# A change to a kernel

A Trainium2 kernel in Tile. Each change is traced through the code before it is run; then its result is given, and at the end why.

## The inputs

The reference program's inputs, by name, type and shape:

~~~text
L0_attn_x: float32 [2, 2048, 512]
L0_attn_q_w: float32 [512, 512]
L0_attn_k_w: float32 [32, 512]
L0_attn_v_w: float32 [32, 512]
L0_attn_o_w: float32 [512, 512]
L0_ffn_router_logits: float32 [512, 8]
L0_ffn_gating_einsum: float32 [8, 2, 512, 512]
L0_ffn_linear: float32 [8, 512, 512]
L0_ffn_per_expert_scale: float32 [8]
L0_ffn_router_scale: float32 [512]
L1_attn_W_in: float32 [512, 1536]
L1_attn_b_in: float32 [1536]
L1_attn_W_out: float32 [512, 512]
L1_attn_b_out: float32 [512]
L1_attn_gamma: float32 [512]
L1_attn_beta: float32 [512]
L1_ffn_gate_w: float32 [1408, 512]
L1_ffn_up_w: float32 [1408, 512]
L1_ffn_down_w: float32 [512, 1408]
L1_ffn_gate_s: float32 [1408]
L1_ffn_up_s: float32 [1408]
L1_ffn_down_s: float32 [512]
~~~

## The kernel

This version passes the check below. Parts that the changes do not touch are left out, as marked.

~~~python
import math
from contextlib import ExitStack
import concourse.bass as bass
import concourse.tile as tile
from concourse import bass_isa, mybir
from concourse._compat import with_exitstack
F32 = mybir.dt.float32
F16 = mybir.dt.float16
I32 = mybir.dt.int32
AF = mybir.ActivationFunctionType
ALU = mybir.AluOpType
AX = mybir.AxisListType
PSUM = bass.MemoryType.PSUM
DRAM = bass.MemoryType.DRAM
PE = mybir.EngineType.PE
P = 128
B = 2
S = 2048
D = 512
KC = D // P
NT = B * S // P
TB = S // P
NB = S // 512
E = 8
LT = 32
WS = 64.0
EPS = 1e-5
TRASH = B * S
H = 16
HD = D // H
NG = 4
SCALE = 1.0 / math.sqrt(HD)
OFF = 60.0
LIM = 55
CR = 16.0
PESUM = 2
DSUM = 1280
I = 1408
KI = I // P
RD = 128
NBIG = 2
NACC = 4
PROD = ((0, 0), (0, 1), (1, 0))
STEP = -1.0
class Ctx:
    pass
def setup(ctx, tc, C):
    nc = tc.nc
    C.nc, C.tc = nc, tc
    C.const = ctx.enter_context(tc.tile_pool(name="const", bufs=1))
    C.psum = ctx.enter_context(tc.tile_pool(name="psum", bufs=1, space=PSUM))
    C.dram = ctx.enter_context(tc.tile_pool(name="dram", bufs=1, space=DRAM))
    c = C.const
    with tc.tile_pool(name="setup", bufs=1) as tp:
        ri = tp.tile([P, 256], I32, name="ri")
        nc.gpsimd.iota(ri, [[1, 256]], base=0, channel_multiplier=0)
        C.iota = c.tile([P, 256], F16, name="iota")
        nc.vector.tensor_copy(C.iota, ri)
        di = tp.tile([P, P], I32, name="di")
        nc.gpsimd.iota(di, [[1, P]], base=0, channel_multiplier=-1)
        df = tp.tile([P, P], F32, name="df")
        nc.vector.tensor_copy(df, di)
        C.ident = c.tile([P, P], F16, name="ident")
        nc.vector.tensor_scalar(C.ident, df, 0.0, None, ALU.is_equal)
        C.tri = c.tile([P, P], F16, name="tri")
        nc.vector.tensor_scalar(C.tri, df, 0.0, None, ALU.is_gt)
        C.ones = c.tile([P, P], F16, name="ones")
        nc.gpsimd.memset(C.ones, 1.0)
        pi = tp.tile([P, 1], I32, name="pi")
        nc.gpsimd.iota(pi, [[0, 1]], base=0, channel_multiplier=1)
        C.pid = c.tile([P, 1], F32, name="pid")
        nc.vector.tensor_copy(C.pid, pi)
        C.mhalf = c.tile([P, 32], F32, name="mhalf")
        nc.gpsimd.memset(C.mhalf, -0.5)
        C.ptrash = c.tile([P, 1], F32, name="ptrash")
        nc.vector.tensor_scalar(C.ptrash, C.pid, float(TRASH), None, ALU.add)
def big(C, name, shape=None, dtype=F32):
    return C.psum.tile(shape or [P, 2, 512], dtype, tag="big", bufs=NBIG, name=name)
def acc(C, name, shape=None, dtype=F32):
    return C.psum.tile(shape or [P, 512], dtype, tag="acc", bufs=NACC, name=name)
def rsqrt(C, out, v, eps):
    nc = C.nc
    nc.gpsimd.tensor_scalar(out, v, eps, None, ALU.add)
    nc.gpsimd.tensor_tensor(out, out, C.mhalf[:, 0 : out.shape[-1]], ALU.pow)
def split(C, hi, lo, src):
    nc = C.nc
    nc.scalar.copy(hi, src)
    nc.vector.tensor_tensor(lo, src, hi, ALU.subtract)
def split_scaled(C, hi, lo, src, scale):
    nc = C.nc
    nc.scalar.activation(hi, src, AF.Copy, scale=scale)
    nc.vector.scalar_tensor_tensor(lo, src, scale, hi, ALU.mult, ALU.subtract)
def ln_stats(C, wk, x, mv):
    st = wk.tile([P, 6], F32, name="bnst", bufs=4)
    C.nc.vector.bn_stats(st, x)
    C.nc.vector.bn_aggr(mv, st)
def ln_split(C, wk, x, xs, mv=None, r=None, tag="xn", bufs=2):
    nc = C.nc
    if mv is None:
        mv = wk.tile([P, 2], F32, name="lnmv", bufs=4)
        r = wk.tile([P, 1], F32, name="lnr", bufs=4)
    ln_stats(C, wk, x, mv)
    rsqrt(C, r, mv[:, 1:2], EPS)
    xn = wk.tile([P, D], F32, name="xn", tag=tag, bufs=bufs)
    nc.vector.tensor_scalar(xn, x, mv[:, 0:1], r, ALU.subtract, ALU.mult)
    split(C, xs[:, 0:D], xs[:, D:], xn)
def turn(C, dst, src):
    nc = C.nc
    ps = acc(C, "tps", [P, 8, P], F16)
    for k in range(8):
        nc.tensor.transpose(ps[:, k, :], src[:, k * P : (k + 1) * P], C.ident)
    nc.scalar.copy(dst, ps)
def mm(C, ps, pairs, lo=0, hi=None):
    n = len(pairs)
    for i in range(lo, n if hi is None else hi):
        C.nc.tensor.matmul(ps, pairs[i][0], pairs[i][1], start=(i == 0), stop=(i == n - 1))
def mm_steps(C, ps, pairs, step=4, cost=0.216):
    n = len(pairs)
    for i in range(0, n, step):
        mm(C, ps, pairs, i, min(n, i + step))
        yield cost * (min(n, i + step) - i)
def run_all(gen):
    for _ in gen:
        pass
class Filler:
    def __init__(self):
        self.gens = []
        self.credit = 0.0
    def add(self, gen):
        self.gens.append(gen)
    def step(self, rate):
        self.credit = min(self.credit + rate, 2 * rate + 1.0)
        live = list(self.gens)
        while live and self.credit > 0:
            g = live.pop(0)
            try:
# ... lines 137 to 144 left out
    def flush(self):
        while self.gens:
            self.step(100.0)
def flat(a):
    return a.rearrange("p j n -> p (j n)")
def tile_rows(a, t):
    return a[t * P : (t + 1) * P, :]
class Moe:
    G = 8
    def __init__(self, C, rp, wk, acc_dram, xn_dram, cw_dram, rlogit, rscale, pes, moe_g, moe_l):
        self.C = C
# ... lines 156 to 158 left out
        self.rp, self.wk = rp, wk
        rl = rp.tile([P, KC, E], F32, name="rl")
        nc.scalar.dma_start(rl, rlogit.rearrange("(k p) e -> p k e", p=P))
        rs = rp.tile([P, KC], F32, name="rs")
        nc.scalar.dma_start(rs, rscale)
        self.rw = rp.tile([P, KC, 2 * E], F16, name="rw")
        r2 = rp.tile([P, KC, E], F32, name="r2")
# ... lines 166 to 169 left out
        self.pes = rp.tile([P, E], F32, name="pes")
        nc.scalar.dma_start(self.pes, pes)
        self.L = rp.tile([P, NT, E], F32, name="L")
        self.mv = rp.tile([P, NT, 2], F32, name="mv")
        self.rstd = rp.tile([P, NT], F32, name="rstd")
        self.base = rp.tile([P, E], F32, name="base")
        nc.vector.memset(self.base, 0.0)
        self.cols = [rp.tile([P, NT], F32, name=f"col{i}") for i in range(2)]
        self.los = [rp.tile([P, NT], F32, name=f"lo{i}") for i in range(2)]
        self.cw = rp.tile([P, NT, E], F32, name="cw")
        ei = rp.tile([P, E], I32, name="ei")
        nc.gpsimd.iota(ei, [[1, E]], base=0, channel_multiplier=0)
        self.ef = rp.tile([P, 1, E], F32, name="ef")
        nc.vector.tensor_copy(self.ef[:, 0, :], ei)
        self.lt = rp.tile([P, 512], F32, name="lt")
    def tile_ln(self, t, x):
        xs = self.wk.tile([P, 2 * D], F16, name="xs", bufs=3)
        ln_split(self.C, self.wk, x, xs, self.mv[:, t, :], self.rstd[:, t : t + 1])
        self.C.nc.sync.dma_start(tile_rows(self.xnD, t), xs)
        return xs
    def tile_turn(self, xs):
        xT = self.wk.tile([P, 8, P], F16, name="xT", bufs=2)
        turn(self.C, xT, xs)
        return xT
    def tile_logits(self, t, xT):
        C = self.C
        nc = C.nc
        ps = acc(C, "lps")
        for k in range(KC):
            nc.tensor.matmul(ps[:, 0 : 2 * E], xT[:, k, :], self.rw[:, k, :], start=(k == 0), stop=False)
        for k in range(KC):
            nc.tensor.matmul(ps[:, 0:E], xT[:, KC + k, :], self.rw[:, k, 0:E], start=False, stop=(k == KC - 1))
        nc.vector.tensor_reduce(
            self.L[:, t, :], ps[:, 0 : 2 * E].rearrange("p (two e) -> p e two", two=2), AX.X, ALU.add
        )
    def group(self, g):
        C = self.C
        nc = C.nc
        wk = self.wk
        G = self.G
        sl = slice(g * G, (g + 1) * G)
        L = self.L[:, sl, :]
        def small(name, w=1, dt=F32):
            return wk.tile([P, G, w], dt, name=name)
        def bc(a):
            return a.broadcast_to([P, G, E])
        V = nc.vector
# ... lines 217 to 247 left out
        ihf = ih.rearrange("p g e -> p (g e)")
        nc.tensor.matmul(pc[:, 0, :, :].rearrange("p g e -> p (g e)"), C.tri, ihf, start=True, stop=True)
        nc.tensor.matmul(pc[:, 1, :, :].rearrange("p g e -> p (g e)"), C.ones, ihf, start=True, stop=True)
        pre = wk.tile([P, G + 1, E], F32, name="pre")
        V.tensor_copy(pre[:, 0, :], self.base)
# ... lines 253 to 290 left out
    def lists(self, g, pool_share=True):
        C = self.C
        nc = C.nc
        V = nc.vector
        wk = self.wk
        G = self.G
        lps = acc(C, "listps", [P, 512])
        n = 2 * G
        for k in range(n):
            t, i = g * G + k // 2, k % 2
            X = nc.gpsimd if pool_share else V
            ol = wk.tile([P, P], F16, name="ol", bufs=4)
            V.tensor_scalar(ol, C.iota[:, 0:P], self.los[i][:, t : t + 1], None, ALU.is_equal)
            oc = wk.tile([P, 2, 256], F16, name="oc", bufs=4)
            X.tensor_scalar(oc[:, 0, :], C.iota, self.cols[i][:, t : t + 1], C.pid, ALU.is_equal, ALU.mult)
            X.tensor_scalar(oc[:, 1, :], C.iota, self.cols[i][:, t : t + 1], float(t + 1), ALU.is_equal, ALU.mult)
            nc.tensor.matmul(lps, ol, oc.rearrange("p a b -> p (a b)"), start=(k == 0), stop=(k == n - 1))
            if k % 4 == 3 and k < n - 1:
                yield 0.9
        if g == 0:
# ... lines 311 to 314 left out
    def finish(self):
        C = self.C
        V = C.nc.vector
# ... lines 318 to 321 left out
        val = rp.tile([P, n], F32, name="val")
        V.tensor_scalar(val, lt[:, n:], 0.0, None, ALU.is_gt)
        tt = rp.tile([P, n], F32, name="tt")
        V.scalar_tensor_tensor(tt, lt[:, n:], 1.0, val, ALU.subtract, ALU.mult)
        row = rp.tile([P, n], F32, name="row")
        V.scalar_tensor_tensor(row, tt, float(P), lt[:, 0:n], ALU.mult, ALU.add)
        self.gidx = rp.tile([P, n], I32, name="gidx")
        V.tensor_copy(self.gidx, row)
        row2 = rp.tile([P, n], F32, name="row2")
        V.scalar_tensor_tensor(row2, lt[:, 0:n], float(NT), tt, ALU.mult, ALU.add)
        self.cidx = rp.tile([P, n], I32, name="cidx")
# ... lines 333 to 336 left out
        nt = rp.tile([P, E], I32, name="nt")
        V.tensor_scalar(nt, self.base, float(P - 1), None, ALU.add)
        self.ntile = rp.tile([P, E], I32, name="ntile")
        V.tensor_scalar(self.ntile, nt, 7, None, ALU.arith_shift_right)
        self.sidx = rp.tile([P, n], I32, name="sidx")
        V.tensor_copy(self.sidx, row)
    def weights(self, e):
        C = self.C
        nc = C.nc
        wp, sp = self.wp, self.sp
        wg = wp.tile([P, 2, KC, 2 * D], F16, name="wg")
        wl = wp.tile([P, 2, KC, D], F16, name="wl")
        for k in range(KC):
            st = sp.tile([P, 2 * D], F32, name="st")
            nc.sync.dma_start(st, self.g[e, k * P : (k + 1) * P, :])
            split_scaled(C, wg[:, 0, k, :], wg[:, 1, k, :], st, WS)
        for k in range(0, KC, 2):
            st = sp.tile([P, 2, D], F32, name="st")
            nc.sync.dma_start(st, self.l[e, k * P : (k + 2) * P, :].rearrange("(k p) f -> p k f", p=P))
            split_scaled(C, wl[:, 0, k : k + 2, :], wl[:, 1, k : k + 2, :], st, WS)
        return wg, wl
    def gather(self, gi, ci):
        nc = self.C.nc
        G = self.wk2.tile([P, 2 * D], F16, name="G", bufs=8)
        nc.gpsimd.indirect_dma_start(G[:, :], None, self.xnD[:, :], bass.IndirectOffsetOnAxis(ap=gi, axis=0))
        cw = self.wk2.tile([P, E], F32, name="cwg", bufs=20)
        nc.gpsimd.indirect_dma_start(cw[:, :], None, self.cwD[:, :], bass.IndirectOffsetOnAxis(ap=ci, axis=0))
        return G, cw
    def load(self, e, col, n):
        xT = self.wk2.tile([P, 8, n * P], F16, name="xTe" if n > 1 else "xTt", bufs=4 if n > 1 else 2)
        gs = [self.gather(self.gidx[:, c : c + 1], self.cidx[:, c : c + 1]) for c in range(col, col + n)]
        return xT, [g[0] for g in gs], [g[1][:, e : e + 1] for g in gs], [self.sidx[:, c : c + 1] for c in range(col, col + n)]
    def turn(self, c, j):
        turn(self.C, c[0][:, :, j * P : (j + 1) * P], c[1][j])
    def gateup(self, w, xT, n):
        C = self.C
        nc = C.nc
        wg = w[0]
        N = n * P
        sfx = "" if n == 4 else "t"
        hT = self.wk2.tile([P, 2, KC, N], F16, name="hT" + sfx)
        for m in range(KC):
# ... lines 379 to 382 left out
            ge = self.wk2.tile([P, N], F32, name="ge" + sfx)
            nc.scalar.activation(ge, pg[:, 0, 0:N], AF.Gelu_apprx_tanh, scale=1.0 / WS)
            h = self.wk2.tile([P, N], F32, name="h" + sfx)
# ... lines 386 to 388 left out
    def down(self, w, hT, c, j):
        C = self.C
        nc = C.nc
        wl = w[1]
        py = acc(C, "py")
        mm(C, py, [(hT[:, a, k, j * P : (j + 1) * P], wl[:, b, k, :]) for k in range(KC) for a, b in PROD])
        y = self.wk2.tile([P, D], F32, name="y", bufs=4)
        nc.vector.tensor_scalar(y, py, c[2][j], 1.0 / (WS * WS), ALU.mult, ALU.mult)
        nc.gpsimd.indirect_dma_start(
            self.accD[:, :], bass.IndirectOffsetOnAxis(ap=c[3][j], axis=0), y[:, :], None, compute_op=ALU.add
        )
    def single(self, w, c):
        self.down(w, self.gateup(w, c[0], 1), c, 0)
    def experts(self, wp, sp, w0=None, extra=None):
        C = self.C
        nc, tc = C.nc, C.tc
        self.wp, self.sp = wp, sp
        with tc.tile_pool(name="moek", bufs=2, reuse_waits="tile") as self.wk2:
            def fetch(e):
                w = w0 if e == 0 and w0 else self.weights(e)
                return w, self.load(e, e * LT, 4), self.load(e, e * LT + 4, 4), self.load(e, e * LT + 8, 1)
            nxt = fetch(0)
            for j in range(4):
                self.turn(nxt[1], j)
            for e in range(E):
                w, c0, c1, t8 = nxt
                n = nc.values_load(self.ntile[0:1, e : e + 1], min_val=0, max_val=LT)
                h0 = self.gateup(w, c0[0], 4)
# ... lines 417 to 420 left out
                if e + 1 < E:
                    nxt = fetch(e + 1)
                if extra:
                    extra(e)
                h1 = self.gateup(w, c1[0], 4)
                for j in range(4):
                    self.down(w, h0, c0, j)
                    if e + 1 < E:
                        self.turn(nxt[1], j)
                for j in range(4):
                    self.down(w, h1, c1, j)
                    if e + 1 < E:
                        self.turn(nxt[2], j)
                if e + 1 < E:
                    self.turn(nxt[3], 0)
                with tc.If(n > 8):
                    self.single(w, t8)
                with tc.If(n > 9):
                    with tc.For_i(9, n, 1) as i:
                        idx = []
                        for name, src in (("gi", self.gidx), ("ci", self.cidx), ("si", self.sidx)):
                            t = self.wk2.tile([P, 1], I32, name=name)
                            nc.vector.tensor_copy(t, src[:, bass.ds(e * LT + i, 1)])
                            idx.append(t[:, :])
                        xT = self.wk2.tile([P, 8, P], F16, name="xTt", bufs=2)
# ... lines 446 to 449 left out
def load_split(C, pool, sp, src, k, n, name):
    nc = C.nc
    w = pool.tile([P, 2, k, n], F16, name=name)
    for i in range(k):
        st = sp.tile([P, n], F32, name="lst", tag="Pt", bufs=3)
        nc.sync.dma_start(st, tile_rows(src, i))
        split_scaled(C, w[:, 0, i, :], w[:, 1, i, :], st, WS)
    return w
class Attn:
    def __init__(self, C, pool, wk, accA, qD, cD, sD, rD, wq, wk3, wkv, wo, hsel):
        self.C = C
        nc = C.nc
        self.accA, self.qD, self.cD, self.sD, self.rD = accA, qD, cD, sD, rD
        self.pool, self.wk = pool, wk
        p = pool
        self.wk3 = load_split(C, p, wk, wk3, KC, 3 * HD, "wk3")
        self.wkv = load_split(C, p, wk, wkv, KC, 2 * HD, "wkv")
        self.wq = load_split(C, p, wk, wq, KC, D, "wq")
        self.wo = load_split(C, p, wk, wo, KC, D, "wo")
        self.ob = p.tile([P, NG, H], F16, name="ob")
        obf = p.tile([P, NG, H], F32, name="obf")
        nc.sync.dma_start(obf, hsel)
        nc.vector.tensor_copy(self.ob, obf)
        self.ones32 = p.tile([P, HD], F32, name="ones32")
        nc.gpsimd.memset(self.ones32, 1.0)
        self.qs = [p.tile([P, H, 512], F16, name=f"qs{i}") for i in range(2)]
        for i in range(2):
            nc.gpsimd.memset(self.qs[i][96:128, :, :], 0.0)
        self.ks = [p.tile([P, S], F16, name=f"ks{i}") for i in range(2)]
        for i in range(2):
            nc.gpsimd.memset(self.ks[i][96:128, :], CR)
        self.V = [p.tile([P, TB, HD], F32, name=f"V{i}") for i in range(2)]
        self.kn = p.tile([P, TB], F32, name="kn")
        self.n2 = p.tile([H, S], F16, name="n2")
        self.aT = {}
    def kv_ln(self, b, qb):
        C = self.C
        out = []
        for j in range(4):
            x = self.wk.tile([P, D], F32, name="ax", bufs=2)
            C.nc.sync.dma_start(x, tile_rows(self.accA, b * TB + qb * 4 + j))
            xs = self.wk.tile([P, 2 * D], F16, name="axs", bufs=4)
            ln_split(C, self.wk, x, xs)
            out.append(xs)
            yield STEP
        self.xs = out
    def kv_turn(self, b, qb):
        xT = self.pool.tile([P, 8, 512], F16, name="axT", tag="axT", bufs=2)
        for j, xs in enumerate(self.xs):
            turn(self.C, xT[:, :, j * P : (j + 1) * P], xs)
            yield 0.45
        self.xT = xT
    def kv_mm(self, b, qb):
        C = self.C
        nc = C.nc
        wk = self.wk
        xT = self.xT
        pk = acc(C, "pk")
        yield from mm_steps(C, pk[0:96, :], [(self.wk3[:, a, k, :], xT[:, x * KC + k, :]) for k in range(KC) for a, x in PROD])
        ks = self.ks[b]
        sl = slice(qb * 512, (qb + 1) * 512)
        kh = wk.tile([96, 512], F16, name="kh")
        nc.scalar.activation(kh, pk[0:96, :], AF.Copy, scale=1.0 / WS)
        nc.vector.tensor_copy(ks[0:32, sl], kh[0:32, :])
        nc.vector.tensor_copy(ks[64:96, sl], kh[64:96, :])
        nc.vector.scalar_tensor_tensor(ks[32:64, sl], pk[32:64, :], 1.0 / WS, kh[32:64, :], ALU.mult, ALU.subtract)
        pv = acc(C, "pkv", [P, 4, 2 * HD])
        for j in range(4):
            mm(C, pv[:, j, :], [(xT[:, x * KC + k, j * P : (j + 1) * P], self.wkv[:, a, k, :]) for k in range(KC) for a, x in PROD])
            yield 0.4
        nc.vector.tensor_scalar(self.V[b][:, qb * 4 : qb * 4 + 4, :], pv[:, :, HD:], 1.0 / WS, None, ALU.mult)
        for j in range(4):
            sq = wk.tile([P, HD], F32, name="ksq")
            nc.scalar.activation(sq, pv[:, j, 0:HD], AF.Square, scale=1.0 / WS, accum_out=self.kn[:, qb * 4 + j : qb * 4 + j + 1])
        pn = acc(C, "pn")
        late = None
        for g in range(NG):
            pq = acc(C, "pq")
            yield from mm_steps(C, pq, [(self.wq[:, a, k, g * P : (g + 1) * P], xT[:, x * KC + k, :]) for k in range(KC) for a, x in PROD])
            qh = wk.tile([P, 2, 512], F16, name="qh")
            nc.scalar.activation(qh[:, 0, :], pq, AF.Copy, scale=1.0 / WS)
            sq = wk.tile([P, 512], F16, name="qsq")
            nc.scalar.activation(sq, pq, AF.Square, scale=1.0 / (8 * WS))
            nc.vector.scalar_tensor_tensor(qh[:, 1, :], pq, 1.0 / WS, qh[:, 0, :], ALU.mult, ALU.subtract)
            nc.sync.dma_start(self.qD[b][qb, :, g, :, :].rearrange("s p n -> p s n"), qh)
            if late is not None:
                nc.tensor.matmul(pn[0:H, :], self.ob[:, g - 1, :], late, start=(g == 1), stop=False)
            late = sq
        yield 0.5
        nc.tensor.matmul(pn[0:H, :], self.ob[:, NG - 1, :], late, start=False, stop=True)
        nc.vector.tensor_copy(self.n2[:, qb * 512 : (qb + 1) * 512], pn[0:H, :])
        yield 0.5
    def bound(self, b):
        C = self.C
        nc = C.nc
        wk = self.wk
        m = wk.tile([P, 1], F32, name="kmx")
        nc.vector.tensor_reduce(m, self.kn, AX.X, ALU.max)
        m2 = wk.tile([P, 1], F32, name="kmx2")
        nc.gpsimd.partition_all_reduce(m2, m, P, bass_isa.ReduceOp.max)
        mk = wk.tile([P, 1], F32, name="mk")
        nc.vector.tensor_scalar(mk, m2, -1.5 * 1.02 / CR, OFF / (SCALE * CR), ALU.mult, ALU.add)
        c = self.n2
        nc.vector.tensor_scalar(c, c, -64.0 * 1.02 / (6.0 * CR), mk[0:H, :], ALU.mult, ALU.add)
        nc.sync.dma_start(self.cD[b], c)
        mn = wk.tile([H, 1], F32, name="cmn")
        nc.vector.tensor_reduce(mn, c, AX.X, ALU.min)
        m2 = wk.tile([H, 1], F32, name="cmn2")
        nc.vector.tensor_scalar(m2, mn, -SCALE * CR, OFF, ALU.mult, ALU.add)
        m3 = wk.tile([H, 1], F32, name="cmn3")
        nc.gpsimd.partition_all_reduce(m3, m2, H, bass_isa.ReduceOp.max)
        m4 = wk.tile([1, 1], I32, name="cmn4")
        nc.vector.tensor_scalar(m4, m3[0:1, :], 10000.0, 0.0, ALU.min, ALU.max)
        return m4
    def load_q(self, b, qb, shift=True):
        nc = self.C.nc
        qs = self.qs[(b * NB + qb) % 2]
        for r, s in ((0, 0), (1, 0), (2, 1)):
            nc.sync.dma_start(qs[32 * r : 32 * r + 32, :, :], self.qD[b][qb, s].rearrange("g (j p) n -> p (g j) n", p=HD))
        if shift:
            nc.sync.dma_start(qs[96:97, :, :], self.cD[b][None, :, qb * 512 : (qb + 1) * 512])
        return qs
    def fix(self, b, qb):
        C = self.C
        nc = C.nc
        wk = self.wk
        qs, ks = self.load_q(b, qb, False), self.ks[b]
        mx = wk.tile([P, H * 4], F32, name="fmx")
        for h in range(H):
            for t in range(4):
                m4 = wk.tile([P, 4], F32, name="fm4")
                for c in range(2):
                    ps = big(C, "fps")
                    for u in range(2):
                        n = (2 * c + u) * 512
                        nc.tensor.matmul(ps[:, u, :], qs[0:96, h, t * P : (t + 1) * P], ks[0:96, n : n + 512], start=True, stop=True)
                    nc.vector.tensor_reduce(m4[:, 2 * c : 2 * c + 2], ps, AX.X, ALU.max)
                nc.vector.tensor_reduce(mx[:, h * 4 + t : h * 4 + t + 1], m4, AX.X, ALU.max)
        mh = wk.tile([P, H * 4], F16, name="fmh")
        nc.vector.tensor_scalar(mh, mx, -1.0 / CR, None, ALU.mult)
        pt = acc(C, "fpt", [P, P], F16)
        nc.tensor.transpose(pt[0 : H * 4, :], mh, C.ident)
        mt = wk.tile([H * 4, P], F16, name="fmt")
        nc.vector.tensor_copy(mt, pt[0 : H * 4, :])
        nc.sync.dma_start(self.cD[b][:, qb * 512 : (qb + 1) * 512].rearrange("h (t q) -> h t q", q=P), mt)
    def qk(self, b, q, g, kt):
        C = self.C
        nc = C.nc
        qs, ks = self.qs[(b * NB + q) % 2], self.ks[b]
        Pt = self.wk.tile([P, 4, 512], F32, name="Pt", bufs=3)
        for u in range(2):
            ps = big(C, "qk")
            for j in range(2):
                nc.tensor.matmul(ps[:, j, :], ks[:, kt * P : (kt + 1) * P], qs[:, 4 * g + 2 * u + j, :], start=True, stop=True)
            nc.scalar.activation(Pt[:, 2 * u : 2 * u + 2, :], ps, AF.Exp, scale=SCALE)
        return Pt
    def cols(self, ps, lhs, rhs, start, stop):
        for j in range(4):
            self.C.nc.tensor.matmul(
                ps[32 * j : 32 * j + 32, :], lhs, rhs[:, j, :], start=start, stop=stop, tile_position=(0, 32 * j)
            )
    def region(self, b, fill, rate, on_block):
        C = self.C
        nc = C.nc
        wk = self.wk
        steps = [(q, g, kt) for q in range(NB) for g in range(NG) for kt in range(TB)]
        self.load_q(b, 0)
        nxt = self.qk(b, *steps[0])
        last = TB - 1
        for i, (q, g, kt) in enumerate(steps):
            Pt = nxt
            if g == 0 and kt == 0:
                on_block(q)
                pvs4 = []
            if g == 0 and kt == 4 and q + 1 < NB:
                self.load_q(b, q + 1)
            if i + 1 < len(steps):
                nxt = self.qk(b, *steps[i + 1])
            if kt == 0:
                pv, sm = acc(C, "pv"), None
                ac = wk.tile([P, 2048], F32, name="pac", bufs=1)
            self.cols(pv, self.V[b][:, kt, :], Pt, kt == 0, kt == last)
            if 1 <= kt < TB - PESUM:
                nc.vector.tensor_tensor(ac[:, 0:DSUM], flat(prev)[:, 0:DSUM] if kt == 1 else ac[:, 0:DSUM], flat(Pt)[:, 0:DSUM], ALU.add)
                nc.gpsimd.tensor_tensor(ac[:, DSUM:], flat(prev)[:, DSUM:] if kt == 1 else ac[:, DSUM:], flat(Pt)[:, DSUM:], ALU.add)
            elif kt >= TB - PESUM:
                if sm is None:
                    sm = acc(C, "sm")
                self.cols(sm, self.ones32, Pt, kt == TB - PESUM, False)
            prev = Pt
            if kt == last:
                self.cols(sm, self.ones32, ac.rearrange("p (j n) -> p j n", j=4), False, True)
                pvs = wk.tile([P, 512], F32, name="pvs", bufs=4)
                nc.scalar.copy(pvs, pv)
                s = wk.tile([P, 512], F32, name="sms", bufs=1)
# ... lines 645 to 647 left out
                pvs4.append(pvs)
                if g == NG - 1:
                    self.norm(b, q, pvs4)
            fill.step(rate)
    def norm(self, b, q, pvs4):
        C = self.C
        nc = C.nc
        wk = self.wk
        r = wk.tile([P, 64], F32, name="nr")
# ... lines 657 to 660 left out
        for g in range(NG):
            rs = wk.tile([P, 512], F32, name="nrs")
            nc.sync.dma_start(rs, self.rD[4 * g : 4 * g + 4, None, :].broadcast_to([4, HD, 512]))
            pvs = pvs4[g]
            nc.vector.tensor_tensor(pvs, pvs, rs, ALU.mult)
            aT = self.pool.tile([P, 2, 512], F16, name="aT", tag="aT", bufs=6)
# ... lines 667 to 669 left out
    def out(self, b, qb, sink):
        C = self.C
        nc = C.nc
        aT = self.aT.pop((b, qb))
        tail = []
        for j in range(4):
            t = b * TB + qb * 4 + j
            x = self.wk.tile([P, D], F32, name="ox", bufs=2)
            nc.sync.dma_start(x, tile_rows(self.accA, t))
            po = acc(C, "po")
            yield from mm_steps(C, po, [(aT[g][:, a, j * P : (j + 1) * P], self.wo[:, w, g, :]) for g in range(NG) for a, w in PROD])
            nc.vector.scalar_tensor_tensor(x, po, 1.0 / WS, x, ALU.mult, ALU.add)
            tail.append(sink(t, x))
            if len(tail) > 1:
                yield from tail[-2]
        yield STEP
        yield STEP
        yield from tail[-1]
class FfnWeights:
    def __init__(self, C, pool, wg, wu, wd):
        self.C = C
        self.src = (wg, wu, wd)
        self.gu = pool.tile([P, 2, KC, I], F16, name="wguh")
        self.dn = pool.tile([P, KI, D], F16, name="wdnh")
        self.bad = pool.tile([P, 40], F32, name="bad")
        self.todo = list(enumerate(self.pieces(self.gu, self.dn)))
        self.n = len(self.todo)
    def pieces(self, gu, dn):
        wg, wu, wd = self.src
        for u, w in enumerate((wg, wu)):
            for k in range(KC):
                for c in range(0, I, 512):
                    n = min(512, I - c)
                    yield w[k * P : (k + 1) * P, c : c + n], gu[:, u, k, c : c + n], n
        for k in range(KI):
            yield tile_rows(wd, k), dn[:, k, :], D
    def load(self, sp, count):
        nc = self.C.nc
        for i, (src, dst, n) in self.todo[:count]:
            st = sp.tile([P, n], F32, name="fst", tag="fst", bufs=2)
            nc.sync.dma_start(st, src)
            nc.scalar.copy(dst, st)
            ne = sp.tile([P, n], F16, name="fne", tag="fne", bufs=1)
            nc.vector.scalar_tensor_tensor(ne, st, 1.0, dst, ALU.mult, ALU.not_equal, accum_out=self.bad[:, i : i + 1])
        self.todo = self.todo[count:]
    def flag(self, sp):
        nc = self.C.nc
        nc.vector.tensor_reduce(self.bad[:, 38:39], self.bad[:, 0 : self.n], AX.X, ALU.max)
        nc.gpsimd.partition_all_reduce(self.bad[:, 39:40], self.bad[:, 38:39], P, bass_isa.ReduceOp.max)
        flag = sp.tile([1, 1], I32, name="flag", bufs=1)
        nc.vector.tensor_copy(flag, self.bad[0:1, 39:40])
        return flag
    def low(self, pool, sp):
        nc = self.C.nc
        gu = pool.tile([P, 2, KC, I], F16, name="wgul")
        dn = pool.tile([P, KI, D], F16, name="wdnl")
        for (src, lo, n), (_, hi, _) in zip(self.pieces(gu, dn), self.pieces(self.gu, self.dn)):
            st = sp.tile([P, n], F32, name="fst", tag="t512", bufs=7)
            nc.sync.dma_start(st, src)
            nc.vector.tensor_tensor(lo, st, hi, ALU.subtract)
        return gu, dn
class Ffn:
    def __init__(self, C, pool, wk, W, gs, us, ds_, exact):
        self.C = C
        self.wk = wk
# ... lines 735 to 737 left out
        self.gs = p.tile([P, KI], F32, name="gs")
        self.us = p.tile([P, KI], F32, name="us")
        self.ds = p.tile([P, D], F32, name="dsb")
# ... lines 741 to 749 left out
    def ln(self, x):
        xs = self.wk.tile([P, 2 * D], F16, name="fxs", tag="xs", bufs=6)
        ln_split(self.C, self.wk, x, xs, tag="t512", bufs=7)
        return xs
    def turns(self, xs4):
        xT = self.wk.tile([P, 8, 512], F16, name="fxT", tag="xT8", bufs=5)
        for j in range(4):
            turn(self.C, xT[:, :, j * P : (j + 1) * P], xs4[j])
        return xT
    def gateup(self, xT, mid={}):
        C = self.C
        nc = C.nc
        wk = self.wk
        hs = []
        for m in range(KI):
# ... lines 765 to 769 left out
            ge = wk.tile([P, 512], F32, name="fge", tag="t512", bufs=7)
            nc.scalar.activation(ge, pg[:, 0, :], AF.Silu, scale=self.gs[:, m : m + 1])
            h = wk.tile([P, 512], F32, name="fh", tag="t512", bufs=7)
            nc.vector.scalar_tensor_tensor(h, pg[:, 1, :], self.us[:, m : m + 1], ge, ALU.mult, ALU.mult)
            hT = wk.tile([P, 2, 512], F16, name="fhT", bufs=13)
# ... lines 775 to 777 left out
    def down(self, hs, j, x):
        C = self.C
        nc = C.nc
        po = acc(C, "fpo")
        mm(C, po, [(hs[m][:, a, j * P : (j + 1) * P], self.wd[w][:, m, :]) for m in range(KI) for w, a in self.prod])
        y = self.wk.tile([P, D], F32, name="fy", tag="t512", bufs=7)
        nc.vector.tensor_tensor(y, po, self.ds, ALU.mult)
        nc.vector.tensor_tensor(x, x, y, ALU.add)
class L1:
    def __init__(self, C, pool, wk, xD, wkv, wqT, wout, b_kv, b_q, b_out, gamma, beta, beta_row, cosT, sinT):
        self.C = C
        self.wk, self.wqT, self.wout = wk, wqT, wout
# ... lines 790 to 792 left out
        self.gam = p.tile([P, KC], F32, name="gam")
        nc.sync.dma_start(self.gam, gamma)
        bet = p.tile([P, KC], F32, name="bet")
        nc.sync.dma_start(bet, beta)
        self.wkv = p.tile([P, 2, KC, 2 * D], F16, name="l1wkv")
        self.bkv = p.tile([P, 2, D], F32, name="bkv")
        nc.sync.dma_start(self.bkv, b_kv.rearrange("(o u d) -> o u d", o=1, u=2).broadcast_to([P, 2, D]))
        self.bout = p.tile([P, D], F32, name="bout")
        nc.sync.dma_start(self.bout, b_out[None, :].broadcast_to([P, D]))
        self.one1 = p.tile([P, 1], F32, name="one1")
        nc.gpsimd.memset(self.one1, 1.0)
        bq = p.tile([P, KC], F32, name="bq")
        nc.sync.dma_start(bq, b_q)
        self.bqr = p.tile([P, 2, KC, P], F16, name="bqr")
        self.raw = (bet, bq, wkv, beta_row)
    def tmp(self):
        return self.wk.tile([P, D], F32, name="l1st", tag="t512", bufs=7)
    def prepare(self):
        C = self.C
        nc = C.nc
        wk = self.wk
        bet, bq, wkv, beta_row = self.raw
        bb = wk.tile([P, D], F32, name="l1bb", bufs=1)
# ... lines 816 to 818 left out
        for k in range(KC):
            for u in range(2):
                st = self.tmp()
                nc.sync.dma_start(st, wkv[k * P : (k + 1) * P, u * D : (u + 1) * D])
                nc.tensor.matmul(pb[:, u, :], bb[:, k * P : (k + 1) * P], st, start=(k == 0), stop=(k == KC - 1))
                sg = self.tmp()
                nc.vector.tensor_scalar(sg, st, self.gam[:, k : k + 1], WS, ALU.mult, ALU.mult)
                sl = slice(u * D, (u + 1) * D)
                split(C, self.wkv[:, 0, k, sl], self.wkv[:, 1, k, sl], sg)
# ... lines 828 to 830 left out
        for k in range(KC):
            st = self.tmp()
            nc.sync.dma_start(st, tile_rows(self.wqT, k))
            nc.vector.tensor_tensor(st, st, betr, ALU.mult)
            s = wk.tile([P, 1], F32, name="l1s1")
            nc.vector.tensor_reduce(s, st, AX.X, ALU.add)
            nc.vector.tensor_scalar(bq[:, k : k + 1], s, bq[:, k : k + 1], WS, ALU.add, ALU.mult)
            f = wk.tile([P, P], F32, name="l1f")
            nc.vector.tensor_copy(f, bq[:, k : k + 1].broadcast_to([P, P]))
            split(C, self.bqr[:, 0, k, :], self.bqr[:, 1, k, :], f)
    def a_ln(self, t, x):
        C = self.C
        nc = C.nc
        wk = self.wk
        V = nc.vector
        mv = wk.tile([P, 2], F32, name="lmv", bufs=4)
        ln_stats(C, wk, x, mv)
        r = wk.tile([P, 4], F32, name="lrs", bufs=4)
# ... lines 849 to 853 left out
        z = wk.tile([P, D], F32, name="lz", tag="t512", bufs=7)
        V.tensor_scalar(z, x, mv[:, 0:1], r[:, 1:2], ALU.subtract, ALU.mult)
        zs = wk.tile([P, 2 * D], F16, name="lzs", tag="xs", bufs=6)
# ... lines 857 to 862 left out
    def a_turn(self, zs4, zD):
        zT = self.wk.tile([P, 8, 512], F16, name="zT", tag="xT8", bufs=5)
        for j in range(4):
            turn(self.C, zT[:, :, j * P : (j + 1) * P], zs4[j])
        self.C.nc.sync.dma_start(zD, zT)
        return zT
    def a_mm(self, b, qb, zT):
        C = self.C
        nc = C.nc
        wk = self.wk
        V = nc.vector
        if qb == 0:
            self.az = self.pool.tile([P, 5 * P], F32, name="az", tag="az", bufs=1)
            V.memset(self.az, 0.0)
        az = self.az
        for j in range(4):
# ... lines 879 to 881 left out
            kv = wk.tile([P, 2, D], F32, name="lkv")
            V.scalar_tensor_tensor(kv, pk, 1.0 / WS, self.bkv, ALU.mult, ALU.add)
            n2 = wk.tile([P, 2], F32, name="ln2", bufs=4)
# ... lines 885 to 887 left out
            w = wk.tile([P, 1], F32, name="lw", bufs=4)
            nc.gpsimd.tensor_tensor(w, n2[:, 0:1], n2[:, 1:2], ALU.mult)
            nc.gpsimd.tensor_tensor(w, w, C.mhalf[:, 0:1], ALU.pow)
            tp = wk.tile([P, 2, RD], F32, name="ltp")
            pos = (qb * 4 + j) * P
            nc.sync.dma_start(tp[:, 0, :], self.cosT[pos : pos + P, :])
            nc.sync.dma_start(tp[:, 1, :], self.sinT[pos : pos + P, :])
            kvu = wk.tile([P, 5 * RD], F32, name="lkvu", bufs=1)
            V.tensor_tensor(kvu[:, 0:D], kv[:, 0, :], kv[:, 1, :], ALU.mult)
            m = wk.tile([P, 2, RD], F32, name="lm", bufs=1)
# ... lines 898 to 904 left out
    def fold(self):
        C = self.C
        nc = C.nc
        V = nc.vector
        wk = self.wk
        wq = wk.tile([P, 2, KC, D], F16, name="lwq", tag="xT8", bufs=5)
# ... lines 911 to 915 left out
        for c in range(5):
            nc.tensor.matmul(pa[:, c : c + 1], self.az[:, c * P : (c + 1) * P], self.one1, start=True, stop=True)
        a = wk.tile([P, 5], F32, name="la")
        V.tensor_copy(a, pa[:, 0:5])
        A = wk.tile([P, KC], F32, name="lA")
        s = wk.tile([P, 1], F32, name="lS")
# ... lines 922 to 926 left out
        wa = wk.tile([P, 2, KC, D], F16, name="lwa", tag="xT8", bufs=5)
# ... lines 928 to 933 left out
    def fold_mm(self, wq, wa):
        C = self.C
        V = C.nc.vector
        wf = self.pool.tile([P, 2, KC, D], F16, name="wf", tag="wf", bufs=1)
        for f in range(KC):
            ps = acc(C, "lpf")
            mm(C, ps, [(wq[:, q, k, f * P : (f + 1) * P], wa[:, a, k, :]) for k in range(KC) for q, a in PROD])
            t = self.tmp()
            V.tensor_scalar(t, ps, self.gam[:, f : f + 1], 1.0 / WS, ALU.mult, ALU.mult)
            split(C, wf[:, 0, f, :], wf[:, 1, f, :], t)
        ps = acc(C, "lpb")
        mm(C, ps, [(self.bqr[:, q, k, :], wa[:, a, k, :]) for k in range(KC) for q, a in PROD])
        bias = self.pool.tile([P, D], F32, name="lbias", tag="lbias", bufs=1)
        V.scalar_tensor_tensor(bias, ps, 1.0 / (WS * WS), self.bout, ALU.mult, ALU.add)
        self.wf, self.bias = wf, bias
    def b_load(self, zD):
        zT = self.wk.tile([P, 8, 512], F16, name="zTb", tag="xT8", bufs=5)
        self.C.nc.sync.dma_start(zT, zD)
        return zT
    def b_mm(self, t, j, zT):
        C = self.C
        nc = C.nc
        x = self.wk.tile([P, D], F32, name="xB", tag="xt", bufs=6)
        nc.sync.dma_start(x, self.xD[t])
        ps = acc(C, "lpy")
        mm(C, ps, [(zT[:, z * KC + k, j * P : (j + 1) * P], self.wf[:, w, k, :]) for k in range(KC) for z, w in PROD])
        nc.vector.scalar_tensor_tensor(x, ps, 1.0 / WS, x, ALU.mult, ALU.add)
        nc.vector.tensor_tensor(x, x, self.bias, ALU.add)
        return x
def tail(C, accB, xD, zD, out, ffn_args, l1_args):
    nc, tc = C.nc, C.tc
    with ExitStack() as ctx:
        pool = ctx.enter_context(tc.tile_pool(name="tailp", bufs=1, reuse_waits="tile"))
        wk = ctx.enter_context(tc.tile_pool(name="tailw", bufs=2, reuse_waits="tile"))
        F = Ffn(C, pool, wk, *ffn_args, True)
        L = L1(C, pool, wk, xD, *l1_args)
        seq = [(1, 0, q) for q in range(4)] + [(1, 1, 0), (1, 1, 1), (2, 0, 0), (2, 0, 1)]
        seq += [(1, 1, 2), (1, 1, 3), (2, 0, 2), (2, 0, 3)] + [(2, 1, q) for q in range(4)]
        n = len(seq)
        def xt():
            return wk.tile([P, D], F32, name="xA", tag="xt", bufs=6)
        def ln_first(b, q):
            out_ = []
            for j in range(4):
                x = xt()
                nc.sync.dma_start(x, tile_rows(accB, b * TB + q * 4 + j))
                out_.append(F.ln(x))
            return out_
# ... lines 982 to 984 left out
        for i, (kind, b, q) in enumerate(seq):
            mid = {}
            prev = seq[i - 1] if i else None
            nxt = seq[i + 1] if i + 1 < n else None
            fold_here = i >= 2 and seq[i - 2][0] == 1 and seq[i - 2][2] == NB - 1
            if i == 0:
                mid[3] = L.prepare
            if prev and prev[0] == 1:
                def at_turn(pb=prev[1], pq=prev[2]):
                    state["zT"] = L.a_turn(state["zs"], zD[pb * NB + pq])
                mid[6] = at_turn
            if fold_here:
                def f0():
                    state["f"] = L.fold()
                def f1():
                    L.fold_mm(*state["f"])
                mid[2], mid[9] = f0, f1
            if nxt and nxt[0] == 1:
                def nl(nb=nxt[1], nq=nxt[2]):
                    state["xs"] = ln_first(nb, nq)
                mid.setdefault(4, nl)
            if nxt and nxt[0] == 2:
                zB = L.b_load(zD[nxt[1] * NB + nxt[2]])
            hs = F.gateup(xT, mid)
            if prev and prev[0] == 1:
                L.a_mm(prev[1], prev[2], state["zT"])
            if nxt and nxt[0] == 2:
                ys = []
                for j in range(4):
                    t = nxt[1] * TB + nxt[2] * 4 + j
                    x = L.b_mm(t, j, zB)
                    ys.append(F.ln(x))
# ... lines 1017 to 1019 left out
            for j in range(4):
                t = b * TB + q * 4 + j
                x = xt()
                nc.sync.dma_start(x, tile_rows(accB, t) if kind == 1 else xD[t])
# ... lines 1024 to 1026 left out
                else:
                    nc.sync.dma_start(tile_rows(out, t), x)
                if j == 1 and nxt:
                    xT = F.turns(state["xs"])
            state["zs"] = zs
def tail_general(C, accB, xD, zD, out, ffn_args, l1_args):
    nc, tc = C.nc, C.tc
    for stage in range(3):
        with ExitStack() as ctx:
            pool = ctx.enter_context(tc.tile_pool(name="tailp", bufs=1))
            wk = ctx.enter_context(tc.tile_pool(name="tailw", bufs=2))
            if stage == 1:
                L = L1(C, pool, wk, xD, *l1_args)
                L.prepare()
            else:
                F = Ffn(C, pool, wk, *ffn_args, False)
            for b in range(B):
                for q in range(NB):
                    ts_ = [b * TB + q * 4 + j for j in range(4)]
                    xs = []
                    for t in ts_:
                        x = wk.tile([P, D], F32, name="xA", tag="xt", bufs=6)
                        nc.sync.dma_start(x, tile_rows(accB, t) if stage == 0 else xD[t])
                        xs.append(L.a_ln(t, x) if stage == 1 else F.ln(x))
                    if stage == 1:
                        L.a_mm(b, q, L.a_turn(xs, zD[b * NB + q]))
                        continue
                    hs = F.gateup(F.turns(xs))
                    for j, t in enumerate(ts_):
                        x = wk.tile([P, D], F32, name="xA", tag="xt", bufs=6)
# ... lines 1057 to 1059 left out
                if stage == 1:
                    L.fold_mm(*L.fold())
                    for q in range(NB):
                        zT = L.b_load(zD[b * NB + q])
                        for j in range(4):
                            t = b * TB + q * 4 + j
                            nc.sync.dma_start(xD[t], L.b_mm(t, j, zT))
@with_exitstack
# ... lines 1068 to 1071 left out
):
    nc = tc.nc
    C = Ctx()
    setup(ctx, tc, C)
    d = C.dram
    accA = d.tile([TRASH + P, D], F32, name="accA")
    accB = d.tile([TRASH + P, D], F32, name="accB")
    xn = [d.tile([B * S, 2 * D], F16, name=f"xn{i}") for i in range(2)]
    cw = [d.tile([B * S, E], F32, name=f"cw{i}") for i in range(2)]
    qD = [d.tile([NB, 2, NG, P, 512], F16, name=f"qD{i}") for i in range(B)]
    cD = [d.tile([H, S], F16, name=f"cD{i}") for i in range(B)]
    sD = d.tile([H, 512], F32, name="sD")
    rD = d.tile([H, 512], F32, name="rD")
    xD = [d.tile([P, D], F32, name=f"xD{i}") for i in range(NT)]
    zD = [d.tile([P, 8, 512], F16, name=f"zD{i}") for i in range(B * NB)]
    moe_args = (rlogit, rscale, pes, moe_g, moe_l)
    ctx.enter_context(tc.manual_schedule(engines={PE}))
    G = Moe.G
    with ExitStack() as mctx:
        wp = mctx.enter_context(tc.tile_pool(name="moew", bufs=2, reuse_waits="tile"))
        sp = mctx.enter_context(tc.tile_pool(name="moes", bufs=4, reuse_waits="tile"))
        rp = mctx.enter_context(tc.tile_pool(name="rp1", bufs=1, reuse_waits="tile"))
        with tc.tile_pool(name="rw1", bufs=2, reuse_waits="tile") as rw:
            M = Moe(C, rp, rw, accA, xn[0], cw[0], *moe_args)
            M.wp, M.sp = wp, sp
            zt = rw.tile([P, D], F32, name="zt", bufs=1)
            nc.gpsimd.memset(zt, 0.0)
            xs, xT = {}, {}
            for t in range(NT + 2):
                if t < NT:
                    xt = rw.tile([P, D], F32, name="x0", bufs=4)
# ... lines 1103 to 1106 left out
                if 0 <= t - 2 < NT:
                    M.tile_logits(t - 2, xT.pop(t - 2))
                    if (t - 2) % G == G - 1:
                        g = (t - 2) // G
                        M.group(g)
                        run_all(M.lists(g, False))
                if t == 24:
                    w0 = M.weights(0)
# ... lines 1115 to 1117 left out
            for a in (accA, accB):
                nc.sync.dma_start(a[TRASH : TRASH + P, :], zt)
        M.experts(wp, sp, w0)
    rctx = ExitStack()
    rp2 = rctx.enter_context(tc.tile_pool(name="rp2", bufs=1, side="right", reuse_waits="tile"))
    with ExitStack() as actx:
        ap = actx.enter_context(tc.tile_pool(name="attn", bufs=1, reuse_waits="tile"))
        aw = actx.enter_context(tc.tile_pool(name="attnw", bufs=2, reuse_waits="tile"))
        A = Attn(C, ap, aw, accA, qD, cD, sD, rD, q_w, k3_w, kv_w, o_w, hsel)
        M2 = Moe(C, rp2, aw, accB, xn[1], cw[1], *moe_args)
        def sink(t, xt):
# ... lines 1129 to 1137 left out
            if t % G == G - 1:
# ... lines 1139 to 1141 left out
                yield STEP
                yield from M2.lists(t // G, False)
        def wait(n):
            for _ in range(n):
                yield STEP
        def chain(*gens):
            for g in gens:
                yield from g
        run_all(A.kv_ln(0, 0))
        run_all(A.kv_turn(0, 0))
        for q in range(NB):
            if q + 1 < NB:
                run_all(A.kv_ln(0, q + 1))
            it = A.kv_mm(0, q)
            for _ in range(6):
                next(it)
            if q + 1 < NB:
                xT = A.xT
                run_all(A.kv_turn(0, q + 1))
            run_all(it)
        prev = None
        for b in range(B):
            m = A.bound(b)
            v = nc.values_load(m[0:1, 0:1], min_val=0, max_val=10000)
            with tc.If(v > LIM):
                for q in range(NB):
                    A.fix(b, q)
            fill = Filler()
            def on_block(q):
                nonlocal prev
                if prev:
                    pb, pq = prev
                    def late(pb=pb, pq=pq):
                        yield from wait(6)
                        yield from A.out(pb, pq, sink)
                    fill.add(late())
                prev = (b, q)
                if b + 1 < B:
                    def kv(q=q):
                        yield from A.kv_ln(b + 1, q)
                        yield STEP
                        yield from A.kv_turn(b + 1, q)
                        yield STEP
                        yield from A.kv_mm(b + 1, q)
                    fill.add(kv())
# ... lines 1187 to 1190 left out
    fp = ctx.enter_context(tc.tile_pool(name="fp", bufs=1, reuse_waits="tile"))
    W = FfnWeights(C, fp, f_gate, f_up, f_down)
    with ExitStack() as mctx:
        wp = mctx.enter_context(tc.tile_pool(name="moew2", bufs=2, reuse_waits="tile"))
        sp = mctx.enter_context(tc.tile_pool(name="moes2", bufs=4, reuse_waits="tile"))
        fs = mctx.enter_context(tc.tile_pool(name="fs", bufs=1, reuse_waits="tile"))
        M2.wp, M2.sp = wp, sp
        res = {}
        def extra(e):
            if 1 <= e <= 5:
                W.load(fs, 8)
            if e == 6:
                res["bad"] = nc.values_load(W.flag(fs)[0:1, 0:1], min_val=0, max_val=1 << 20)
        M2.experts(wp, sp, None, extra)
    rctx.close()
    ffn_args = (W, gate_s, up_s, down_s)
# ... lines 1207 to 1211 left out
def layout(i):
    import numpy as np
    f = {k: np.asarray(v) for k, v in i.items()}
    def col(v):
        return v.reshape(-1, P).T
    perm = np.concatenate([np.arange(0, 256, 2), np.arange(1, 256, 2), np.arange(256, D)])
    w_in, b_in = f["L1_attn_W_in"], f["L1_attn_b_in"]
    wk, wv = f["L0_attn_k_w"].T, f["L0_attn_v_w"].T
    hsel = np.zeros((P, NG, H), np.float32)
    for g in range(NG):
        for p in range(P):
# ... lines 1223 to 1226 left out
    return {
# ... lines 1228 to 1235 left out
        "pes": np.tile(f["L0_ffn_per_expert_scale"][None], (P, 1)),
# ... lines 1237 to 1256 left out
def kernel(**inputs):
# ... lines 1258 to 1262 left out
    for name, a in layout(inputs).items():
        a = np.ascontiguousarray(a)
        arrays[f"in_{name}"] = a
        args[name] = nc.dram_tensor(f"in_{name}", a.shape, mybir.dt.from_np(a.dtype), kind="ExternalInput").ap()
    args["out"] = nc.dram_tensor("out_x", (B * S, D), F32, kind="ExternalOutput").ap()
# ... lines 1268 to 1272 left out
~~~

## The check

Each version is built for the chip and then run in the instruction-level simulator with its race detector on. The run must end, and the outputs must be finite and agree with the reference within bounds. A version can fail by a data race, a semaphore race, a deadlock, NaN or inf, wrong values, a read of memory that it has not written, or a refusal by the build. The simulator fills memory that was never written with NaN and refuses most reads of bytes that still belong to an earlier tile. Tile gives a tile its slot at its first write; tiles of one tag take their slots in the order in which the code first writes them, while other ready work may be reordered; a deadlock over slots is found when the kernel is built. The race detector takes semaphore waits and drains, with what follows from them, as order. Queue order serves between TensorE's matmuls and transposes, except in the row-tile case below; on another engine it does not order a compute instruction's write after an earlier compute instruction's read, whatever the distance. It also counts as data races, when nothing orders them, two engines on one PSUM bank and 32-partition quadrant, reads included; two matmuls from different row tiles of one tiling mode into one bank and quadrant; and two Pool instructions in which different Q7 cores both read or both write the same 16 partitions, the cores being counted from each operand's start partition. A wait on an engine's compute instruction covers its earlier compute instructions. Most reads of SBUF or PSUM bytes last written under another tensor's name are refused, padding included.

## Change 1, to the kernel above

~~~diff
--- before.py
+++ after.py
@@ -451,7 +451,7 @@
     nc = C.nc
     w = pool.tile([P, 2, k, n], F16, name=name)
     for i in range(k):
-        st = sp.tile([P, n], F32, name="lst", tag="Pt", bufs=3)
+        st = sp.tile([P, n], F32, name="lst", tag="Pt", bufs=4)
         nc.sync.dma_start(st, tile_rows(src, i))
         split_scaled(C, w[:, 0, i, :], w[:, 1, i, :], st, WS)
     return w
@@ -596,7 +596,7 @@
         C = self.C
         nc = C.nc
         qs, ks = self.qs[(b * NB + q) % 2], self.ks[b]
-        Pt = self.wk.tile([P, 4, 512], F32, name="Pt", bufs=3)
+        Pt = self.wk.tile([P, 4, 512], F32, name="Pt", bufs=4)
         for u in range(2):
             ps = big(C, "qk")
             for j in range(2):
~~~

### Trace

1. Hunks.
- `load_split`: `st` (`name="lst"`, `tag="Pt"`, pool `sp`, which `Attn` passes as `wk` = `attnw`) goes from `bufs=3` to `bufs=4`. Shapes are [128, 96], [128, 64], [128, 512], [128, 512] F32.
- `qk`: `Pt` ([128, 4, 512] F32, default tag `Pt`, pool `attnw`) goes from `bufs=3` to `bufs=4`. No PSUM bank, index or instruction changes.

2. Tag agreement. Both printed users of tag `Pt` in `attnw` now ask for 4. The slot is sized to the largest tile: 4 × 512 × 4 = 8192 bytes per partition. The tag grows from 24576 to 32768 bytes, +8 KiB.

3. Rotation in `region`. Can a slot be rewritten under a reader? Before the loop step 0 takes slot A. At i=0, `nxt = self.qk(...)` writes step 1 (B) and `self.cols(pv, ...)` reads A. At i=1, step 2 goes to C while `flat(prev)` reads A and `flat(Pt)` reads B, so three are live. At i=2, step 3 needed A back with three slots and now takes D. At kt=8, two are live. At kt=15, `self.cols(sm, self.ones32, Pt, ...)` reads the current tile while the next group's first is written. At i=255 no `nxt` is made. Peak demand is 3, and each reuse follows the release of the old tile, which depends on all its accessors. Both halves, `Pt[:, 0:2, :]` and `Pt[:, 2:4, :]`, are written by the two `Exp` activations before any read, so a fresh slot exposes no unwritten bytes. `st` is filled whole by `nc.sync.dma_start(st, tile_rows(src, i))` before `split_scaled` reads it.

4. Slot deadlock. A fourth slot moves each wait one tile further back, a weaker condition. TensorE order is fixed by `tc.manual_schedule(engines={PE})`, and `big` still has `NBIG = 2` buffers, which limits how far TensorE runs ahead of `Exp`. No new wait edge appears.

5. Space. Does +8 KiB fit? The Trainium skill's "SBUF — State Buffer" page gives 224 KiB per partition, about 208 KiB after the 16 KiB descriptor scratch. Pools live during attention: `const`, `rp2`, `attn`, `attnw`. Bytes per partition follow.

6. `const`: iota 512, ident, tri, ones 768, mhalf 128, pid and ptrash 64 padded: 1472.

7. `attn`: wk3 1536, wkv 1024, wq 8192, wo 8192, ob 128, obf 256, ones32 128, qs 2 × 16384 = 32768, ks 2 × 4096 = 8192, V 2 × 2048 = 4096, kn 64, n2 4096, axT 2 × 8192 = 16384, aT 6 × 2048 = 12288. Sum 97344.

8. `attnw` (default 2 buffers), after the change: Pt 32768, ax 4096, axs 8192, xn 4096, kh 2048, ksq 256, qh 4096, qsq 2048, pac 8192, pvs 8192, sms 2048, nr 512, nrs 4096, ox 4096, fmx 512, fmh 256, fmt 512. Sum 86016. `M2` also uses `aw` as `wk`: xs 6144, xT 4096, ol 1024, oc 4096, pre 576, giving 15936. Small tiles (bnst, lnmv, lnr, kmx, kmx2, mk, cmn to cmn4, fm4) at 32 bytes per slot: 384 + 512 = 896. Printed total 102848.

9. `rp2`: rl 128, rs 32, rw 128, r2 128, pes 32, L 1024, mv 256, rstd 128, base 32, cols and los 512, cw 1024, ei and ef 64, lt 2048: 5536. In `finish`, `lt[:, n:]` against `lt[:, 0:n]` on a 512-wide tile makes n = 256 (E × LT), so val, tt, row, gidx, row2, cidx, sidx take 7 × 1024 = 7168, plus nt and ntile 64. Their pool is the name `rp`, bound on left-out lines; `M2` was built with `rp2`. Sum 12768.

10. Total: 1472 + 97344 + 102848 + 12768 = 214432 bytes. The limit is about 208 KiB, taken here as 208 × 1024 = 212992. The printed tiles alone exceed it by about 1440 bytes. Before the change the same sum is 206240, which leaves about 6752 bytes, consistent with the original passing and smaller than the 8192 added.

11. Left out: the tiles of `group` on lines 217 to 247 and 253 to 290; they can only add to the total. The margin is thin: without the `finish` tiles the sum is 207200, under the limit, and the skill states the limit as approximate. Those tiles sit in a pool opened before `attn` and closed at `rctx.close()`, so they count if the pool reserves its full size while open.

12. Weighing. Rotation, initialisation and deadlock close on the release dependency and the two full `Exp` writes, and values are unchanged. The one fault found is space: 214432 bytes against about 208 KiB, met at build time before any run. The forecast is a refusal for lack of SBUF when the attention pools are placed; a pass remains possible if the usable space is somewhat larger or the `finish` tiles do not overlap with `attnw`.

Verdict before the run: the build refuses it (chance of passing: 20 in 100).

### Result

The version was refused by the build.

~~~text
ValueError: Not enough space for pool "attnw" with 106.5625 kb per partition, max_allocated=0 in MemoryType.SB. There was 98.875 kb per partition left
  Pool allocated at kernel.py:1125
  line 1269, in kernel: tile_kernel(tc, **args)
~~~

## Trying a fix

Step 10 found this fault, though its overrun was too small. Pool `attnw` asks for 106.5625 kb and 98.875 kb are left, 7.6875 kb short. The fourth 8 KiB `Pt` slot sets it off. A repair must free that much while `Pt` keeps four.

~~~diff
--- before.py
+++ after.py
@@ -95,5 +95,5 @@
     C.nc.vector.bn_stats(st, x)
     C.nc.vector.bn_aggr(mv, st)
-def ln_split(C, wk, x, xs, mv=None, r=None, tag="xn", bufs=2):
+def ln_split(C, wk, x, xs, mv=None, r=None, tag="xn", bufs=1):
     nc = C.nc
     if mv is None:
@@ -487,5 +487,5 @@
         out = []
         for j in range(4):
-            x = self.wk.tile([P, D], F32, name="ax", bufs=2)
+            x = self.wk.tile([P, D], F32, name="ax", bufs=1)
             C.nc.sync.dma_start(x, tile_rows(self.accA, b * TB + qb * 4 + j))
             xs = self.wk.tile([P, 2 * D], F16, name="axs", bufs=4)
@@ -527,5 +527,5 @@
             pq = acc(C, "pq")
             yield from mm_steps(C, pq, [(self.wq[:, a, k, g * P : (g + 1) * P], xT[:, x * KC + k, :]) for k in range(KC) for a, x in PROD])
-            qh = wk.tile([P, 2, 512], F16, name="qh")
+            qh = wk.tile([P, 2, 512], F16, name="qh", bufs=1)
             nc.scalar.activation(qh[:, 0, :], pq, AF.Copy, scale=1.0 / WS)
             sq = wk.tile([P, 512], F16, name="qsq")
@@ -660,5 +660,5 @@
         out = []
         for g in range(NG):
-            rs = wk.tile([P, 512], F32, name="nrs")
+            rs = wk.tile([P, 512], F32, name="nrs", bufs=1)
             nc.sync.dma_start(rs, self.rD[4 * g : 4 * g + 4, None, :].broadcast_to([4, HD, 512]))
             pvs = pvs4[g]
~~~

One slot less for each of `xn`, `ax`, `qh` and `nrs` frees 4 × 2048 bytes, so `attnw` needs 98.5625 kb against 98.875 kb. Every printed use of these tiles ends before the next tile of the tag is traced, and none feeds a matmul, so one slot should not deadlock. The risk is a left-out line that holds one of these tiles longer or uses its tag; a new wait that closes a cycle with the fixed TensorE order seems unlikely. Chance of passing: 88 in 100.

The patched version passed the check.

The pass confirms that four tags at one slot each free enough space, and that their single slots close no wait cycle. It was not run on a chip. The patch cures the fault and keeps both `bufs=4` lines. It gives up the overlap of successive `xn`, `ax`, `qh` and `nrs` tiles; the `ln_split` default also takes it from `xn` in `rw1`. No run tested one hunk alone.

## Why change 1 failed

The rule comes from the message: a pool must fit in the SBUF that the pools already open leave free. Before the change, three slots of tag `Pt` kept `attnw` within that space, with 320 bytes to spare. The Trainium skill's "SBUF — State Buffer" page gives about 208 KiB as usable; less the printed tiles of `const`, `rp2` and `attn`, 111584 bytes, that comes within 160 bytes of what the message reports as left.

On a chip. The build refuses this version, so no program exists and nothing reaches a chip.

The trace in hindsight. The forecast was right, and step 10 decided it. One clause is false: step 12 held a pass possible if the `finish` tiles did not overlap with `attnw`. By the message, 101248 bytes were left for the 109120 asked; without those tiles 101248 + 7232 = 108480 would be left, still 640 short.

Step 10's 1440 and 6752 cover printed tiles only; the shortfall is 7872 and the earlier headroom 320. Step 8's 102848 lacks 6272 bytes, likely of left-out tiles. Step 9 rested on left-out lines for the pool of the `finish` tiles, and step 11 left open whether they count while `attnw` is open; they likely do, as the space left is close to the sum that includes them.

Steps 3 and 4 are borne out by the patched version, which passed with four `Pt` slots. The trace named no second fault, and the run showed none.

To carry over. When `bufs` rises on a tag, multiply the largest tile of that tag by the added slots and add up every pool open at that point. Treat the headroom from the printed tiles as an upper bound, since tiles on unseen lines only shrink it.
